# Graph layer with edge attention: softmax over edges, node update, residual add

A Trainium2 kernel in Tile, and a series of changes to it. Each change is traced through the code, then its result is given.

The kernel normalises 512 node rows, splits float32 operands into `F32R` high and low parts, and walks `plan`, sixteen steps of three-matmul products whose weight units are loaded one step ahead into sixteen `piece` slots. PE is under `tc.manual_schedule`, so its instructions keep code order; Tile orders the other engines by dependencies and slots. The host-side `clock`, `queue` and `later` decide where edge scores, `lower`, transposes, `softmax` and `spread` are placed between the product steps. Most products use the two `pd` PSUM slots, while `product_hh`, edge scores, row transposes and `spread` use the three `pe` slots. A running column maximum rescales `mat`, whose column sums normalise the result at the end; `general_path` runs when an index window is too wide.

## The inputs

The reference program's inputs, by name, type and shape:

~~~text
x: float32 [512, 1024]
src: int32 [8704]
dst: int32 [8704]
L0_gnn_W_hh: float32 [2048, 1024]
L0_gnn_b_hh: float32 [1024]
L0_gnn_W_oo: float32 [2048, 1024]
L0_gnn_b_oo: float32 [1024]
L0_gnn_W_ho: float32 [2048, 1024]
L0_gnn_b_ho: float32 [1024]
L0_gnn_W_a: float32 [1024, 1]
L0_gnn_b_a: float32 [1]
L0_gnn_W_hn: float32 [2048, 1024]
L0_gnn_b_hn: float32 [1024]
L0_gnn_W_on: float32 [2048, 1024]
L0_gnn_b_on: float32 [1024]
~~~

## The kernel

This version passes the check below.

~~~python
from collections import deque
from contextlib import ExitStack
import concourse.bass as bass
import concourse.tile as tile
from concourse import bass_isa, mybir
from concourse._compat import with_exitstack
from concourse.masks import make_identity
F32 = mybir.dt.float32
F32R = mybir.dt.float32r
BF16 = mybir.dt.bfloat16
F16 = mybir.dt.float16
I32 = mybir.dt.int32
AF = mybir.ActivationFunctionType
ALU = mybir.AluOpType
AX = mybir.AxisListType
PSUM = bass.MemoryType.PSUM
TCARGS = dict(schedule_with_timeline_sim=True)
LOW = -1.0e38
EPS = 1e-5
NPIECE = 16
LEAD = 1.2
MAT_AFTER = 14.0
EDGE_COST = 2.5
STEP = 0.648
UP = 2.0 ** 15
FIRST_POOL = (2,)
ZONE_POOL = [(1, 2, 3)] * 15
def layernorm_relu(nc, pool, xt, out, tag):
    P, D = xt.shape
    st = pool.tile([P, 2, 6], F32, name=f"{tag}_st")
    for c in range(2):
        nc.vector.bn_stats(out=st[:, c], in_=xt[:, c * (D // 2):(c + 1) * (D // 2)])
    mv = pool.tile([P, 2], F32, name=f"{tag}_mv")
    nc.vector.bn_aggr(out=mv, in_=st)
    v = pool.tile([P, 4], F32, name=f"{tag}_rs")
    nc.vector.tensor_scalar(v[:, 0:1], mv[:, 1:2], EPS, None, op0=ALU.add)
    nc.scalar.activation(v[:, 3:4], v[:, 0:1], AF.Sqrt)
    nc.vector.reciprocal(v[:, 1:2], v[:, 3:4])
    nc.vector.tensor_tensor(v[:, 2:3], v[:, 1:2], v[:, 1:2], ALU.mult)
    nc.vector.tensor_scalar(v[:, 2:3], v[:, 2:3], v[:, 0:1], -0.5, op0=ALU.mult, op1=ALU.mult)
    nc.vector.tensor_scalar(v[:, 2:3], v[:, 2:3], 1.5, v[:, 1:2], op0=ALU.add, op1=ALU.mult)
    nc.vector.tensor_scalar(v[:, 3:4], mv[:, 0:1], v[:, 2:3], -1.0, op0=ALU.mult, op1=ALU.mult)
    nc.scalar.activation(out, xt, AF.Relu, bias=v[:, 3:4], scale=v[:, 2:3])
def general_path(tc, x, src, dst, W, b, w_a, b_a, out):
    nc = tc.nc
    N, D = x.shape
    P = 128
    KD = D // P
    MT = N // P
    NT = src.shape[0] // P
    H = 512
    NH = D // H
    types = [("hh", 0, 2), ("oo", 2, 12), ("ho", 12, NT)]
    kinds = {}
    for t, lo, hi in types:
        for j in range(lo, hi):
            kinds[j] = t
    with ExitStack() as ctx:
        cp = ctx.enter_context(tc.tile_pool(name="ge_c", bufs=1))
        wp = ctx.enter_context(tc.tile_pool(name="ge_w", bufs=1))
        wk = ctx.enter_context(tc.tile_pool(name="ge_k", bufs=2))
        ps = ctx.enter_context(tc.tile_pool(name="ge_p", bufs=2, space=PSUM))
        pa = ctx.enter_context(tc.tile_pool(name="ge_a", bufs=1, space=PSUM))
        ident = cp.tile([P, P], F32, name="ge_ident")
        make_identity(nc, ident)
        ones = cp.tile([1, P], F32, name="ge_ones")
        nc.vector.memset(ones, 1.0)
        onec = cp.tile([P, 1], F32, name="ge_onec")
        nc.vector.memset(onec, 1.0)
        iota = cp.tile([P, N], F32, name="ge_iota")
        nc.gpsimd.iota(iota, pattern=[[1, N]], base=0, channel_multiplier=0,
                       allow_small_or_imprecise_dtypes=True)
        wab = cp.tile([P, D], F32, name="ge_wa")
        nc.sync.dma_start(out=wab, in_=w_a.rearrange("d o -> o d").to_broadcast([P, D]))
        bab = cp.tile([P, 1], F32, name="ge_ba")
        nc.sync.dma_start(out=bab, in_=b_a[None, :].to_broadcast([P, 1]))
        idx = {}
        for name, ap in (("s", src), ("d", dst)):
            row_i = wk.tile([NT, P], I32, name=f"ge_{name}ri")
            nc.sync.dma_start(out=row_i, in_=ap.rearrange("(j p) -> j p", p=P))
            row = wk.tile([NT, P], F32, name=f"ge_{name}r")
            nc.vector.tensor_copy(row, row_i)
            pt = ps.tile([P, H], F32, name="ge_mm")
            nc.tensor.transpose(pt[:, :NT], row, ident[:NT, :NT])
            f = cp.tile([P, NT], F32, name=f"ge_{name}f")
            nc.vector.tensor_copy(f, pt[:, :NT])
            i = cp.tile([P, NT], I32, name=f"ge_{name}i")
            nc.vector.tensor_copy(i, f)
            idx[name] = (f, i)
        src_f, src_i = idx["s"]
        dst_f, dst_i = idx["d"]
        h = cp.tile([P, MT, D], F32, name="ge_h")
        hT = cp.tile([P, KD, N], F32, name="ge_hT")
        for m in range(MT):
            xt = wk.tile([P, D], F32, name="ge_x")
            nc.sync.dma_start(out=xt, in_=x[m * P:(m + 1) * P])
            layernorm_relu(nc, wk, xt, h[:, m], "ge")
            for k in range(KD):
                pt = ps.tile([P, H], F32, name="ge_mm")
                nc.tensor.transpose(pt[:, :P], h[:, m, k * P:(k + 1) * P], ident)
                nc.scalar.copy(hT[:, k, m * P:(m + 1) * P], pt[:, :P])
        def half_product(lhsT, w_top, bias, put, ms):
            for n in range(NH):
                wt = wp.tile([P, KD, H], F32, name="ge_wt")
                nc.sync.dma_start(
                    out=wt, in_=w_top[:, n * H:(n + 1) * H].rearrange("(k p) n -> p k n", p=P))
                if bias is not None:
                    bt = wk.tile([1, H], F32, name="ge_bt")
                    nc.sync.dma_start(out=bt, in_=bias[None, n * H:(n + 1) * H])
                for m in ms:
                    pt = ps.tile([P, H], F32, name="ge_mm")
                    for k in range(KD):
                        nc.tensor.matmul(pt, lhsT[:, k, m * P:(m + 1) * P], wt[:, k], start=(k == 0),
                                         stop=(k == KD - 1 and bias is None))
                    if bias is not None:
                        nc.tensor.matmul(pt, ones, bt, start=False, stop=True)
                    put(m, n, pt)
        tabs = {}
        for t, _, _ in types:
            for part in range(2):
                tab = tc.dram_tile([N, D], F32, name=f"ge_t_{t}{part}")
                tabs[t, part] = tab
                def put(m, n, pt, tab=tab):
                    o = wk.tile([P, H], F32, name="ge_o")
                    nc.scalar.copy(o, pt)
                    nc.scalar.dma_start(out=tab[m * P:(m + 1) * P, n * H:(n + 1) * H], in_=o)
                half_product(hT, W[t][part * D:(part + 1) * D], b[t] if part else None, put, range(MT))
        L = cp.tile([P, NT], F32, name="ge_L")
        R = cp.tile([P, N], F32, name="ge_R")
        nc.vector.memset(R, LOW)
        for j in range(NT):
            a = wk.tile([P, D], F32, name="ge_ga")
            nc.gpsimd.indirect_dma_start(out=a, out_offset=None, in_=tabs[kinds[j], 0],
                                         in_offset=bass.IndirectOffsetOnAxis(ap=src_i[:, j:j + 1], axis=0))
            c = wk.tile([P, D], F32, name="ge_gb")
            nc.gpsimd.indirect_dma_start(out=c, out_offset=None, in_=tabs[kinds[j], 1],
                                         in_offset=bass.IndirectOffsetOnAxis(ap=dst_i[:, j:j + 1], axis=0))
            nc.vector.tensor_tensor(a, a, c, ALU.add)
            nc.vector.scalar_tensor_tensor(c, a, 0.0, wab, op0=ALU.max, op1=ALU.mult,
                                           accum_out=L[:, j:j + 1])
            nc.vector.tensor_tensor(L[:, j:j + 1], L[:, j:j + 1], bab, ALU.add)
            pen = wk.tile([P, N], F32, name="ge_pen")
            nc.vector.tensor_scalar(pen, iota, dst_f[:, j:j + 1], LOW, op0=ALU.not_equal, op1=ALU.mult)
            nc.vector.scalar_tensor_tensor(R, pen, L[:, j:j + 1], R, op0=ALU.add, op1=ALU.max)
        M = cp.tile([P, N], F32, name="ge_M")
        nc.gpsimd.partition_all_reduce(M, R, P, bass_isa.ReduceOp.max)
        nc.vector.tensor_scalar(M, M, LOW / 2, None, op0=ALU.max)
        mat_ps = pa.tile([P, MT, N], F32, name="ge_mat")
        for j in range(NT):
            pen = wk.tile([P, N], F32, name="ge_pen")
            nc.vector.tensor_scalar(pen, iota, dst_f[:, j:j + 1], LOW, op0=ALU.not_equal, op1=ALU.mult)
            nc.vector.scalar_tensor_tensor(pen, pen, L[:, j:j + 1], M, op0=ALU.add, op1=ALU.subtract)
            ex = wk.tile([P, N], F32, name="ge_ex")
            nc.scalar.activation(ex, pen, AF.Exp)
            oh = wk.tile([P, N], F32, name="ge_oh")
            nc.vector.tensor_scalar(oh, iota, src_f[:, j:j + 1], None, op0=ALU.is_equal)
            for s in range(MT):
                nc.tensor.matmul(mat_ps[:, s], oh[:, s * P:(s + 1) * P], ex, start=(j == 0), stop=(j == NT - 1))
        mat = cp.tile([P, MT, N], F32, name="ge_mats")
        for s in range(MT):
            nc.vector.tensor_copy(mat[:, s], mat_ps[:, s])
        rden = cp.tile([P, MT], F32, name="ge_rden")
        for m in range(MT):
            pt = ps.tile([P, H], F32, name="ge_mm")
            for s in range(MT):
                nc.tensor.matmul(pt[:, :1], mat[:, s, m * P:(m + 1) * P], onec, start=(s == 0), stop=(s == MT - 1))
            nc.vector.tensor_scalar(rden[:, m:m + 1], pt[:, :1], 0.5, None, op0=ALU.max)
        nc.vector.reciprocal(rden, rden)
        zT = cp.tile([P, KD, N], F32, name="ge_zT")
        for k in range(KD):
            pt = ps.tile([P, H], F32, name="ge_mm")
            for s in range(MT):
                nc.tensor.matmul(pt, h[:, s, k * P:(k + 1) * P], mat[:, s], start=(s == 0), stop=(s == MT - 1))
            nc.vector.tensor_copy(zT[:, k], pt)
        top = cp.tile([P, MT, D], F32, name="ge_top")
        for t, ms in (("hn", range(0, 1)), ("on", range(1, MT))):
            def put_top(m, n, pt):
                nc.scalar.copy(top[:, m, n * H:(n + 1) * H], pt)
            half_product(hT, W[t][:D], b[t], put_top, ms)
            def put_out(m, n, pt):
                cols = slice(n * H, (n + 1) * H)
                o = wk.tile([P, H], F32, name="ge_o")
                nc.vector.scalar_tensor_tensor(o, pt, rden[:, m:m + 1], top[:, m, cols],
                                               op0=ALU.mult, op1=ALU.add)
                xt = wk.tile([P, H], F32, name="ge_xo")
                nc.sync.dma_start(out=xt, in_=x[m * P:(m + 1) * P, cols])
                nc.vector.scalar_tensor_tensor(o, o, 0.0, xt, op0=ALU.max, op1=ALU.add)
                nc.scalar.dma_start(out=out[m * P:(m + 1) * P, cols], in_=o)
            half_product(zT, W[t][D:], None, put_out, ms)
def fast_path(tc, x, src, dst, W, b, w_a, b_a, out):
    nc = tc.nc
    N, D = x.shape
    P = 128
    KD = D // P
    MT = N // P
    NT = src.shape[0] // P
    H = 512
    NH = D // H
    WD = 64
    groups = [("hh", 0, 2)] + [("oo", 2 + 5 * i, 7 + 5 * i) for i in range(2)] + \
             [("ho", 12 + 7 * i, 19 + 7 * i) for i in range(8)]
    NG = len(groups)
    GM = 7
    first = {"hh": 0, "oo": 1, "ho": 3}
    BI = {t: i for i, t in enumerate(b)}
    ctx = ExitStack()
    with ctx:
        pool = lambda name, bufs, **k: ctx.enter_context(tc.tile_pool(name=name, bufs=bufs, **k))
        cp = pool("c", 1)
        wp = pool("w", NPIECE)
        rp = pool("raw", 3)
        big = pool("big", 1)
        pd = pool("pd", 2, space=PSUM)
        pe = pool("pe", 3, space=PSUM)
        h_tab = tc.dram_tile([N, D], F32, name="h_tab")
        top_tab = tc.dram_tile([N, D], F32, name="top_tab")
        dst_row = tc.dram_tile([NT, P], F16, name="dst_row")
        a_tab = {("ho", n): tc.dram_tile([N, H], F32, name=f"a_ho{n}") for n in range(NH)}
        a_oo = tc.dram_tile([N, D], F32, name="a_oo")
        for n in range(NH):
            a_tab["oo", n] = a_oo[:, n * H:(n + 1) * H]
        def load_unit(rows, on_pool, pool=None):
            his, los = [], []
            for i in range(KD // 2):
                raw = rp.tile([P, 2, H], F32, name="raw")
                nc.sync.dma_start(out=raw, in_=rows(i))
                hi = (pool or wp).tile([P, 2, H], F32R, name="piece")
                lo = (pool or wp).tile([P, 2, H], F32R, name="piece")
                nc.scalar.copy(hi, raw)
                eng = nc.gpsimd if i in on_pool else nc.vector
                eng.tensor_tensor(lo, raw, hi.bitcast(F32), ALU.subtract)
                his.append(hi)
                los.append(lo)
            return his, los
        def load_w(t, part, n, on_pool, pool=None):
            w = W[t][part * D:(part + 1) * D, n * H:(n + 1) * H].rearrange("(i k p) n -> i p k n", k=2, p=P)
            return load_unit(lambda i: w[i], on_pool, pool)
        def product(pt, lh, ll, unit, start=True, stop=True):
            his, los = unit
            for k in range(KD):
                s = start and k == 0
                nc.tensor.matmul(pt, lh(k), his[k // 2][:, k % 2], start=s, stop=False)
                nc.tensor.matmul(pt, lh(k), los[k // 2][:, k % 2], start=False, stop=False)
                nc.tensor.matmul(pt, ll(k), his[k // 2][:, k % 2], start=False, stop=(stop and k == KD - 1))
                yield STEP
        ctx.enter_context(tc.manual_schedule(engines={mybir.EngineType.PE}))
        xts = []
        for m in range(MT):
            xts.append(wp.tile([P, D], F32, name="piece"))
            nc.sync.dma_start(out=xts[m], in_=x[m * P:(m + 1) * P])
        rows = {}
        for name, ap in (("d", dst), ("s", src)):
            r = cp.tile([NT, P], I32, name=f"{name}_ri")
            nc.scalar.dma_start(out=r, in_=ap.rearrange("(j p) -> j p", p=P))
            rows[name] = r
        ident = cp.tile([P, P], F32, name="ident")
        make_identity(nc, ident)
        hTh = big.tile([P, KD, N], F32R, name="hTh")
        hTl = big.tile([P, KD, N], F32R, name="hTl")
        def ln_tile(m):
            h = wp.tile([P, D], F32, name="piece")
            layernorm_relu(nc, cp, xts[m], h, f"ln{m}")
            nc.scalar.dma_start(out=h_tab[m * P:(m + 1) * P], in_=h)
            return h
        def transpose_tile(m, h):
            for c in range(2):
                pt = pe.tile([P, 2, 4, P], F32, name="pe")[:, 0]
                for i in range(4):
                    nc.tensor.transpose(pt[:, i], h[:, (4 * c + i) * P:(4 * c + i + 1) * P], ident)
                hi = hTh[:, 4 * c:4 * c + 4, m * P:(m + 1) * P]
                nc.scalar.copy(hi, pt)
                nc.vector.tensor_tensor(hTl[:, 4 * c:4 * c + 4, m * P:(m + 1) * P], pt, hi.bitcast(F32), ALU.subtract)
        hs_nat = [ln_tile(0)]
        unit = {}
        unit["ho", 0, 0] = load_w("ho", 0, 0, FIRST_POOL)
        hs_nat += [ln_tile(m) for m in range(1, MT)]
        rf = {}
        for name in ("d", "s"):
            f = cp.tile([NT, P], F32, name=f"{name}_rf")
            nc.vector.tensor_copy(f, rows[name])
            rf[name] = f
        d16 = cp.tile([NT, P], F16, name="d16")
        nc.vector.tensor_copy(d16, rows["d"])
        nc.scalar.dma_start(out=dst_row, in_=d16)
        mnx = cp.tile([NT, 2], F32, name="mnx")
        nc.vector.tensor_reduce(mnx[:, 0:1], rf["d"], axis=AX.X, op=ALU.min)
        nc.vector.tensor_reduce(mnx[:, 1:2], rf["d"], axis=AX.X, op=ALU.max)
        pt = pd.tile([P, 4, P], F32, name="pd")
        nc.tensor.transpose(pt[:, 0, :NT], rf["d"], ident[:NT, :NT])
        nc.tensor.transpose(pt[:, 1, :NT], rf["s"], ident[:NT, :NT])
        for i in range(2):
            nc.tensor.matmul(pt[:, 2 + i, :NT], mnx[:, i:i + 1].to_broadcast([NT, P]), ident[:NT, :NT],
                             start=True, stop=True)
        dst_f = cp.tile([P, NT], F32, name="dst_f")
        nc.vector.tensor_copy(dst_f, pt[:, 0, :NT])
        src_f = cp.tile([P, NT], F32, name="src_f")
        nc.vector.tensor_copy(src_f, pt[:, 1, :NT])
        src_i = cp.tile([P, NT], I32, name="src_i")
        nc.vector.tensor_copy(src_i, src_f)
        mm = cp.tile([P, 2, NT], F32, name="mm")
        nc.vector.tensor_copy(mm, pt[:, 2:4, :NT])
        base = cp.tile([P, NG], F32, name="base")
        last = cp.tile([P, NG], F32, name="last")
        for t, g0, ng, j0, nt in (("hh", 0, 1, 0, 2), ("oo", 1, 2, 2, 5), ("ho", 3, 8, 12, 7)):
            v = mm[:, :, j0:j0 + ng * nt].rearrange("p a (g t) -> p a g t", t=nt)
            nc.vector.tensor_reduce(base[:, g0:g0 + ng], v[:, 0], axis=AX.X, op=ALU.min)
            nc.vector.tensor_reduce(last[:, g0:g0 + ng], v[:, 1], axis=AX.X, op=ALU.max)
        nc.vector.tensor_scalar(base, base, float(N - WD), None, op0=ALU.min)
        nc.vector.tensor_tensor(last, last, base, ALU.subtract)
        flag = cp.tile([P, 1], F32, name="flag")
        nc.vector.tensor_reduce(flag, last, axis=AX.X, op=ALU.max)
        nc.vector.tensor_scalar(flag, flag, float(WD), None, op0=ALU.is_ge)
        ints = cp.tile([1, NG + 1], I32, name="ints")
        nc.vector.tensor_copy(ints[:, :NG], base[0:1])
        nc.vector.tensor_copy(ints[:, NG:NG + 1], flag[0:1])
        flag_d = tc.dram_tile([1, 1], I32, name="flag_d")
        nc.scalar.dma_start(out=flag_d, in_=ints[:, NG:NG + 1])
        regs = [nc.values_load(ints[0:1, g:g + 1], engines=[mybir.EngineType.DVE, mybir.EngineType.Activation],
                               min_val=0, max_val=N - WD,
                               skip_runtime_bounds_check_because="the value is clamped to its range on chip")
                for g in range(NG)]
        rel = cp.tile([P, NT], F32, name="rel")
        for g, (t, j0, j1) in enumerate(groups):
            nc.vector.tensor_scalar(rel[:, j0:j1], dst_f[:, j0:j1], base[:, g:g + 1], None, op0=ALU.subtract)
        iota = cp.tile([P, WD], F32, name="iota")
        nc.gpsimd.iota(iota, pattern=[[1, WD]], base=0, channel_multiplier=0, allow_small_or_imprecise_dtypes=True)
        iota_n = cp.tile([P, N], F16, name="iota_n")
        nc.gpsimd.iota(iota_n, pattern=[[1, N]], base=0, channel_multiplier=0, allow_small_or_imprecise_dtypes=True)
        pmod = cp.tile([P, 1], F32, name="pmod")
        nc.gpsimd.iota(pmod, pattern=[[0, 1]], base=0, channel_multiplier=1, allow_small_or_imprecise_dtypes=True)
        over = cp.tile([P, 1], F32, name="over")
        nc.vector.tensor_scalar(over, pmod, float(WD), -float(WD), op0=ALU.is_ge, op1=ALU.mult)
        nc.vector.tensor_tensor(pmod, pmod, over, ALU.add)
        npwin = cp.tile([P, NG], F32, name="npwin")
        nc.vector.tensor_scalar(npwin, base, pmod, -1.0, op0=ALU.add, op1=ALU.mult)
        wab = cp.tile([P, D], F32, name="wab")
        nc.scalar.dma_start(out=wab, in_=w_a.rearrange("d o -> o d").to_broadcast([P, D]))
        bab = cp.tile([P, 1], F32, name="bab")
        nc.scalar.dma_start(out=bab, in_=b_a[None, :].to_broadcast([P, 1]))
        transpose_tile(0, hs_nat[0])
        NB = len(b)
        braw = rp.tile([NB, D], F32, name="raw")
        for t, i in BI.items():
            nc.scalar.dma_start(out=braw[i:i + 1], in_=b[t][None, :])
        bhl = cp.tile([WD, D], F32R, name="bhl")
        nc.vector.memset(bhl.bitcast(F32), 0.0)
        nc.scalar.copy(bhl[0:NB], braw)
        nc.vector.tensor_tensor(bhl[32:32 + NB], braw, bhl[0:NB].bitcast(F32), ALU.subtract)
        row32 = cp.tile([WD, 1], F32, name="row32")
        nc.vector.tensor_scalar(row32, pmod[0:WD], 32.0, -32.0, op0=ALU.is_ge, op1=ALU.mult)
        nc.vector.tensor_tensor(row32, row32, pmod[0:WD], ALU.add)
        sel = cp.tile([WD, NB, P], F32R, name="sel")
        for i in range(NB):
            nc.vector.tensor_scalar(sel[:, i], row32.to_broadcast([WD, P]), float(i), None, op0=ALU.is_equal)
        neg = cp.tile([P, P], F32R, name="neg")
        nc.vector.tensor_scalar(neg, ident, -1.0, None, op0=ALU.mult)
        def add_bias(pt, t, n, M=P, start=True, stop=False):
            nc.tensor.matmul(pt, sel[:, BI[t], :M], bhl[:, n * H:(n + 1) * H], start=start, stop=stop)
        M_row = cp.tile([P, N], F32, name="M_row")
        nc.vector.memset(M_row, LOW / 2)
        mat = cp.tile([P, MT, N], F32, name="mat")
        nc.gpsimd.memset(mat, 0.0)
        L = cp.tile([P, NH, NT], F32, name="L")
        nc.vector.memset(L[:, 1], 0.0)
        ectx = ExitStack()
        with ectx:
            epool = lambda name, bufs: ectx.enter_context(tc.tile_pool(name=name, bufs=bufs))
            ap_ = epool("A", 3)
            tp = epool("t", 1)
            NB_WIN = 8
            bp = epool("B", NB_WIN)
            made, left = [], {}
            hwp = epool("hw", 2)
            op = epool("o", 2)
            sp = epool("s", 1)
            qp = epool("q", 4)
            clock = {"pe": 0.0, "dve": 0.0}
            later, queue, bw, hw, ohT, ended, waiting = [], deque(), {}, {}, {}, set(), []
            def put_off(after, f):
                later.append((clock["pe"] + after, f))
            def take():
                f, cost = queue.popleft()
                clock["dve"] = max(clock["dve"], clock["pe"]) + cost
                f()
            def between():
                while True:
                    due = [x for x in later if x[0] <= clock["pe"]]
                    if due:
                        later.remove(due[0])
                        due[0][1]()
                    elif queue and clock["dve"] <= clock["pe"] + LEAD:
                        take()
                    else:
                        return
            def run(steps):
                for cost in steps:
                    clock["pe"] += cost
                    between()
            def windows(g0, ng, n):
                if g0 >= first["ho"] or n == 0:
                    lt = []
                    for s, hT in enumerate((hTh, hTl)):
                        w = hwp.tile([P, KD, P], F32R, name=f"hw{s}")
                        for i in range(ng):
                            nc.scalar.copy(w[:, :, i * WD:(i + 1) * WD],
                                           hT[:, :, bass.ds(regs[g0 + i], WD)].bitcast(F32))
                        lt.append(w)
                    hw[g0] = lt
                return hw[g0]
            def window_product(t, n, g0, ng):
                M = ng * WD
                lt = windows(g0, ng, n)
                pt = pd.tile([P, H], F32, name="pd")
                add_bias(pt[:M], t, n, M)
                yield from product(pt[:M], lambda k: lt[0][:, k, :M], lambda k: lt[1][:, k, :M], unit[t, 1, n],
                                   start=False)
                half = [slice(i * WD, (i + 1) * WD) for i in range(2)]
                for i in range(ng):
                    made.append((g0 + i, n))
                    while len(made) > NB_WIN and left[made[-1 - NB_WIN]] > 0:
                        take()
                    left[g0 + i, n] = groups[g0 + i][2] - groups[g0 + i][1]
                    w = bp.tile([P, H], F32R, name="bw")
                    nc.scalar.copy(w[half[i]], pt[half[i]])
                    bw[g0 + i, n] = w
                def lower(i):
                    w = bw[g0 + i, n]
                    nc.tensor.matmul(pt[:M], neg[half[i], :M], w[half[i]], start=False, stop=True,
                                     skip_group_check=True)
                    nc.scalar.copy(w[half[1 - i]], pt[half[i]])
                    if i + 1 < ng:
                        put_off(2.0, lambda: lower(i + 1))
                    else:
                        for g in range(g0, g0 + ng):
                            if t == "ho" or (t == "oo" and n == NH - 1):
                                push(g, n)
                put_off(2.0, lambda: lower(0))
            def table_product(t, n, m):
                pt = pd.tile([P, H], F32, name="pd")
                yield from product(pt, lambda k: hTh[:, k, m * P:(m + 1) * P], lambda k: hTl[:, k, m * P:(m + 1) * P],
                                   unit[t, 0, n])
                o = tp.tile([P, H], F32, name="to")
                nc.scalar.copy(o, pt)
                nc.sync.dma_start(out=a_tab[t, n][m * P:(m + 1) * P], in_=o)
            def top_product(t, n, m):
                pt = pd.tile([P, H], F32, name="pd")
                add_bias(pt, t, n)
                yield from product(pt, lambda k: hTh[:, k, m * P:(m + 1) * P], lambda k: hTl[:, k, m * P:(m + 1) * P],
                                   unit[t, 0, n], start=False)
                o = tp.tile([P, H], F32, name="to")
                nc.scalar.copy(o, pt)
                nc.sync.dma_start(out=top_tab[m * P:(m + 1) * P, n * H:(n + 1) * H], in_=o)
            def onehot_T(g, j, n):
                t, j0, j1 = groups[g]
                if (g, n) not in ohT:
                    k = (j1 - j0) * P
                    r = op.tile([P, GM * P], F16, name="dstb", bufs=1)
                    nc.sync.dma_start(out=r[:, :k], in_=dst_row[j0:j1].rearrange("(o j) p -> o (j p)", o=1)
                                      .to_broadcast([P, k]))
                    o = op.tile([P, GM * P], F32R, name="ohT")
                    nc.scalar.activation(r[:, :k], r[:, :k], AF.Abs, bias=npwin[:, g:g + 1])
                    nc.scalar.activation(o[:, :k], r[:, :k], AF.Relu, bias=1.0, scale=-1.0)
                    ohT[g, n] = o
                return ohT[g, n][:, (j - j0) * P:(j - j0 + 1) * P]
            def score(pt, cols, j, n):
                nc.vector.scalar_tensor_tensor(pt, pt, 0.0, wab[:, cols], op0=ALU.max, op1=ALU.mult,
                                               accum_out=L[:, n, j:j + 1])
            def gather(a, tab, j):
                nc.gpsimd.indirect_dma_start(out=a, out_offset=None, in_=tab,
                                             in_offset=bass.IndirectOffsetOnAxis(ap=src_i[:, j:j + 1], axis=0))
            def edges_ho(pair, n):
                a = ap_.tile([P, 2, H], F32, name="A")
                pt = pe.tile([P, 2, H], F32, name="pe")
                for i, (g, j) in enumerate(pair):
                    gather(a[:, i], a_tab["ho", n], j)
                for i, (g, j) in enumerate(pair):
                    nc.tensor.matmul(pt[:, i], onehot_T(g, j, n), bw[g, n], start=True, stop=True)
                    left[g, n] -= 1
                clock["pe"] += 0.43
                nc.vector.tensor_tensor(pt, pt, a, ALU.add)
                for i, (g, j) in enumerate(pair):
                    score(pt[:, i], slice(n * H, (n + 1) * H), j, n)
            def edges_oo(g, j):
                a = ap_.tile([P, 2, H], F32, name="A")
                pt = pe.tile([P, 2, H], F32, name="pe")
                gather(a.rearrange("p k n -> p (k n)"), a_oo, j)
                for n in range(NH):
                    nc.tensor.matmul(pt[:, n], onehot_T(g, j, 0), bw[g, n], start=True, stop=True)
                    left[g, n] -= 1
                clock["pe"] += 0.43
                nc.vector.tensor_tensor(pt, pt, a, ALU.add)
                score(pt.rearrange("p k n -> p (k n)"), slice(0, D), j, 0)
            def product_hh(n):
                pt = pe.tile([P, 2, H], F32, name="pe")
                for j in range(2):
                    e = slice(j * P, (j + 1) * P)
                    yield from product(pt[:, j], lambda k: hs[0][k // 4][:, k % 4, e],
                                       lambda k: hs[1][k // 4][:, k % 4, e], unit["hh", 0, n], stop=False)
                    nc.tensor.matmul(pt[:, j], onehot_T(0, j, 0), bw[0, n], start=False, stop=True)
                    left[0, n] -= 1
                for j in range(2):
                    score(pt[:, j], slice(n * H, (n + 1) * H), j, n)
                clock["dve"] += 1.2
                if n == NH - 1:
                    finish(0)
            def softmax(g):
                t, j0, j1 = groups[g]
                nt = j1 - j0
                win = bass.ds(regs[g], WD)
                Lg = sp.tile([P, GM], F32, name="Lg")
                nc.vector.scalar_tensor_tensor(Lg[:, :nt], L[:, 0, j0:j1], bab, L[:, 1, j0:j1], op0=ALU.add, op1=ALU.add)
                pen = sp.tile([P, GM, WD], F32, name="pen")
                nc.vector.tensor_tensor(pen[:, :nt], iota[:, None, :].to_broadcast([P, nt, WD]),
                                        rel[:, j0:j1, None].to_broadcast([P, nt, WD]), ALU.not_equal)
                T = sp.tile([P, GM, WD], F32, name="T", bufs=2)
                for i in range(nt):
                    nc.scalar.activation(T[:, i], pen[:, i], AF.Identity, bias=Lg[:, i:i + 1], scale=LOW)
                mx = sp.tile([P, WD], F32, name="mx")
                nc.vector.tensor_reduce(mx, T[:, :nt].rearrange("p t w -> p w t"), axis=AX.X, op=ALU.max)
                mg = sp.tile([P, WD], F32, name="mg")
                nc.gpsimd.partition_all_reduce(mg, mx, P, bass_isa.ReduceOp.max)
                nc.vector.tensor_tensor(mg, mg, M_row[:, win], ALU.max)
                fac = sp.tile([P, WD], F32, name="fac", bufs=2)
                nc.vector.tensor_tensor(fac, M_row[:, win], mg, ALU.subtract)
                nc.scalar.activation(fac, fac, AF.Exp)
                nc.vector.tensor_copy(M_row[:, win], mg)
                nc.vector.tensor_tensor(T[:, :nt], T[:, :nt], mg[:, None, :].to_broadcast([P, nt, WD]), ALU.subtract)
                nc.scalar.activation(T[:, :nt], T[:, :nt], AF.Exp)
                parts = sp.tile([P, GM, 2, WD], F16, name="parts", bufs=2)
                nc.scalar.activation(parts[:, :nt, 0], T[:, :nt], AF.Copy, scale=UP)
                nc.vector.scalar_tensor_tensor(parts[:, :nt, 1], T[:, :nt], UP, parts[:, :nt, 0],
                                               op0=ALU.mult, op1=ALU.subtract)
                oh = []
                for j in range(j0, j1):
                    o = qp.tile([P, N], F16, name="oh", bufs=GM)
                    nc.vector.tensor_scalar(o, iota_n, src_f[:, j:j + 1], None, op0=ALU.is_equal)
                    oh.append(o)
                return oh, parts, fac
            def spread(g, oh, parts, fac):
                t, j0, j1 = groups[g]
                nt = j1 - j0
                win = bass.ds(regs[g], WD)
                pt = pe.tile([P, 2, MT, 2 * WD], F32, name="pe")[:, 0]
                for s in range(MT):
                    for i in range(nt):
                        nc.tensor.matmul(pt[:, s], oh[i][:, s * P:(s + 1) * P],
                                         parts[:, i].rearrange("p k w -> p (k w)"), start=(i == 0), stop=(i == nt - 1))
                mw = mat[:, :, win]
                nc.vector.tensor_tensor(mw, mw, fac[:, None, :].to_broadcast([P, MT, WD]), ALU.mult)
                for i in range(2):
                    nc.vector.tensor_tensor(mw, mw, pt[:, :, i * WD:(i + 1) * WD], ALU.add)
                clock["pe"] += 0.066 * MT * nt
            def finish(g):
                args = softmax(g)
                put_off(MAT_AFTER, lambda: spread(g, *args))
            def push(g, n):
                t, j0, j1 = groups[g]
                for j in range(j0, j1):
                    if t == "oo":
                        queue.append((lambda g=g, j=j: edges_oo(g, j), 2.3))
                        continue
                    waiting.append((g, j))
                    if len(waiting) == 2:
                        queue.append((lambda p=tuple(waiting), n=n: edges_ho(p, n), EDGE_COST))
                        if n == NH - 1:
                            for q, _ in waiting:
                                if q not in ended and (q < g or j == j1 - 1):
                                    ended.add(q)
                                    queue.append((lambda q=q: finish(q), 5.5))
                        waiting.clear()
                if t == "oo":
                    queue.append((lambda g=g: finish(g), 4.5))
            def hh_sources():
                hsrc, out_ = [], ([], [])
                for j in range(2):
                    hg = ap_.tile([P, D], F32, name="A")
                    gather(hg, h_tab, j)
                    hsrc.append(hg)
                for c in range(2):
                    for s in range(2):
                        out_[s].append(hwp.tile([P, 4, 2 * P], F32R, name=f"hw{s}"))
                def transpose(c, j):
                    pt = pe.tile([P, 2, 4, P], F32, name="pe")[:, 0]
                    for k in range(4):
                        nc.tensor.transpose(pt[:, k], hsrc[j][:, (4 * c + k) * P:(4 * c + k + 1) * P], ident)
                    hi = out_[0][c][:, :, j * P:(j + 1) * P]
                    nc.scalar.copy(hi, pt)
                    nc.vector.tensor_tensor(out_[1][c][:, :, j * P:(j + 1) * P], pt, hi.bitcast(F32), ALU.subtract)
                for i in range(4):
                    put_off(5.0 + 1.5 * i, lambda i=i: transpose(i // 2, i % 2))
                return out_
            plan = [("ho", 0, 0), ("ho", 1, 0), ("ho", 0, 1), ("oo", 0, 0), ("ho", 1, 1), ("oo", 0, 1),
                    ("oo", 1, 0), ("oo", 1, 1), ("hh", 1, 0), ("hh", 1, 1), ("hn", 0, 0), ("hh", 0, 0),
                    ("hh", 0, 1), ("on", 0, 0), ("hn", 0, 1), ("on", 0, 1)]
            hu = None
            for i, (t, part, n) in enumerate(plan):
                if i == 9:
                    hs = hh_sources()
                if i + 1 < len(plan):
                    unit[plan[i + 1]] = load_w(*plan[i + 1], ZONE_POOL[i])
                    clock["dve"] += 1.14 * (4 - len(ZONE_POOL[i]))
                else:
                    hu = load_unit(lambda i: h_tab[i * P:(i + 1) * P].rearrange("p (k n) -> p k n", k=2), (1, 3))
                if t in ("hn", "on"):
                    for m in (range(0, 1) if t == "hn" else range(1, MT)):
                        run(top_product(t, n, m))
                elif t == "hh" and part == 0:
                    run(product_hh(n))
                elif part == 0:
                    for m in range(MT):
                        if i == 0 and m + 1 < MT:
                            put_off(STEP * 5.5, lambda m=m: transpose_tile(m + 1, hs_nat[m + 1]))
                        run(table_product(t, n, m))
                else:
                    ng = sum(1 for g in groups if g[0] == t)
                    for g0 in range(0, ng, 2):
                        run(window_product(t, n, first[t] + g0, min(2, ng - g0)))
            while queue or later:
                clock["pe"] += 0.5
                between()
        fp = ctx.enter_context(tc.tile_pool(name="f", bufs=3))
        mp = ctx.enter_context(tc.tile_pool(name="m", bufs=1))
        w2 = ctx.enter_context(tc.tile_pool(name="w2", bufs=8))
        bot = {}
        for n in range(NH):
            bot["hn", n] = load_w("hn", 1, n, (1, 3))
            bot["on", n] = load_w("on", 1, n, (1, 3), w2)
        matr = ([], [])
        for s in range(MT):
            hi = mp.tile([P, N], F32R, name=f"mh{s}")
            lo = mp.tile([P, N], F32R, name=f"ml{s}")
            nc.scalar.copy(hi, mat[:, s])
            nc.vector.tensor_tensor(lo, mat[:, s], hi.bitcast(F32), ALU.subtract)
            matr[0].append(hi)
            matr[1].append(lo)
        onec = cp.tile([P, 1], F32, name="onec")
        nc.vector.memset(onec, 1.0)
        rden = cp.tile([P, MT], F32, name="rden")
        pt = pd.tile([P, MT, 2], F32, name="pd")
        for m in range(MT):
            for s in range(MT):
                nc.tensor.matmul(pt[:, m, :1], mat[:, s, m * P:(m + 1) * P], onec, start=(s == 0), stop=(s == MT - 1))
        nc.vector.tensor_scalar(rden, pt[:, :, 0], UP / 2, None, op0=ALU.max)
        nc.vector.reciprocal(rden, rden)
        zTh = big.tile([P, KD, N], F32R, name="hTh")
        zTl = big.tile([P, KD, N], F32R, name="hTl")
        for k in range(KD):
            pt = pd.tile([P, H], F32, name="pd")
            cols = slice((k % 4) * P, (k % 4 + 1) * P)
            for s in range(MT):
                hh, hl = hu[0][s][:, k // 4, cols], hu[1][s][:, k // 4, cols]
                nc.tensor.matmul(pt, hh, matr[0][s], start=(s == 0), stop=False)
                nc.tensor.matmul(pt, hh, matr[1][s], start=False, stop=False)
                nc.tensor.matmul(pt, hl, matr[0][s], start=False, stop=(s == MT - 1))
            nc.scalar.copy(zTh[:, k], pt)
            nc.vector.tensor_tensor(zTl[:, k], pt, zTh[:, k].bitcast(F32), ALU.subtract)
        def end(m, n, pt):
            cols = slice(n * H, (n + 1) * H)
            tt = fp.tile([P, H], F32, name="tt")
            nc.sync.dma_start(out=tt, in_=top_tab[m * P:(m + 1) * P, cols])
            xt = fp.tile([P, H], F32, name="xt")
            nc.sync.dma_start(out=xt, in_=x[m * P:(m + 1) * P, cols])
            nc.vector.scalar_tensor_tensor(tt, pt, rden[:, m:m + 1], tt, op0=ALU.mult, op1=ALU.add)
            nc.vector.scalar_tensor_tensor(tt, tt, 0.0, xt, op0=ALU.max, op1=ALU.add)
            nc.sync.dma_start(out=out[m * P:(m + 1) * P, cols], in_=tt)
        pts = [t[:, i] for t in (pe.tile([P, 2, H], F32, name="pe") for _ in range(2)) for i in range(2)]
        for k in range(KD):
            for m in range(MT):
                his, los = bot["hn" if m == 0 else "on", 0]
                zh, zl = zTh[:, k, m * P:(m + 1) * P], zTl[:, k, m * P:(m + 1) * P]
                nc.tensor.matmul(pts[m], zh, his[k // 2][:, k % 2], start=(k == 0), stop=False)
                nc.tensor.matmul(pts[m], zh, los[k // 2][:, k % 2], start=False, stop=False)
                nc.tensor.matmul(pts[m], zl, his[k // 2][:, k % 2], start=False, stop=(k == KD - 1))
        for m in range(MT):
            end(m, 0, pts[m])
        for m in range(MT):
            pt = pd.tile([P, H], F32, name="pd")
            run(product(pt, lambda k: zTh[:, k, m * P:(m + 1) * P], lambda k: zTl[:, k, m * P:(m + 1) * P],
                    bot["hn" if m == 0 else "on", 1]))
            end(m, 1, pt)
    return flag_d
@with_exitstack
def gnn_kernel(ctx, tc, x, src, dst, W_hh, b_hh, W_oo, b_oo, W_ho, b_ho, W_a, b_a, W_hn, b_hn, W_on, b_on, out):
    W = {"hh": W_hh, "oo": W_oo, "ho": W_ho, "hn": W_hn, "on": W_on}
    b = {"hh": b_hh, "oo": b_oo, "ho": b_ho, "hn": b_hn, "on": b_on}
    flag_d = fast_path(tc, x, src, dst, W, b, W_a, b_a, out)
    nc = tc.nc
    fc = ctx.enter_context(tc.tile_pool(name="flag", bufs=1))
    fl = fc.tile([1, 1], I32, name="fl")
    nc.sync.dma_start(out=fl, in_=flag_d)
    wide = nc.values_load(fl[0:1, 0:1], min_val=0, max_val=1,
                          skip_runtime_bounds_check_because="the value is a comparison's")
    with tc.If(wide != 0):
        general_path(tc, x, src, dst, W, b, W_a, b_a, out)
_INS = ["x", "src", "dst", "L0_gnn_W_hh", "L0_gnn_b_hh", "L0_gnn_W_oo", "L0_gnn_b_oo", "L0_gnn_W_ho", "L0_gnn_b_ho",
        "L0_gnn_W_a", "L0_gnn_b_a", "L0_gnn_W_hn", "L0_gnn_b_hn", "L0_gnn_W_on", "L0_gnn_b_on"]
_OUTS = [((512, 1024), "float32")]
def kernel(**inputs):
    import numpy as _np
    import concourse.bacc as _bacc
    from concourse.bass_utils import run_bass_kernel_spmd as _run
    nc = _bacc.Bacc("TRN2", target_bir_lowering=False, num_devices=1)
    arrays, args = {}, []
    for name in _INS:
        a = _np.ascontiguousarray(inputs[name])
        n = f"in_{name}_dram"
        args.append(nc.dram_tensor(n, a.shape, mybir.dt.from_np(a.dtype), kind="ExternalInput").ap())
        arrays[n] = a
    for i, (shape, dt) in enumerate(_OUTS):
        args.append(nc.dram_tensor(f"out_{i}_dram", shape, mybir.dt.from_np(_np.dtype(dt)),
                                   kind="ExternalOutput").ap())
    with tile.TileContext(nc, **TCARGS) as tc:
        gnn_kernel(tc, *args)
    if not nc.is_finalized():
        nc.finalize()
    r = _run(nc, [arrays], core_ids=[0])
    return r.results[0]["out_0_dram"]
~~~

## The check

Each version is built for the chip and then run in the instruction-level simulator with its race detector on. The run must end, and the outputs must be finite and agree with the reference within bounds. A version can fail by a data race (a PSUM bank conflict among them), a semaphore race, a deadlock, NaN or inf, wrong values, a read of memory that it has not written, or a refusal by the build. The simulator fills memory that was never written with NaN and refuses most reads of bytes that still belong to an earlier tile. Tile gives a tile its slot at its first write; tiles of one tag take their slots in the order in which the code first writes them, while other ready work may be reordered; a deadlock over slots is found when the kernel is built.

## Change 1, to the kernel above

~~~diff
--- before.py
+++ after.py
@@ -389,27 +389,24 @@
                         later.remove(due[0])
                         due[0][1]()
                     elif queue and clock["dve"] <= clock["pe"] + LEAD:
-                        take()
+                        f, cost = queue.popleft()
+                        clock["dve"] = max(clock["dve"], clock["pe"]) + cost
+                        f()
                     else:
                         return
             def run(steps):
                 for cost in steps:
                     clock["pe"] += cost
                     between()
-            def windows(g0, ng, n):
-                if g0 >= first["ho"] or n == 0:
-                    lt = []
-                    for s, hT in enumerate((hTh, hTl)):
-                        w = hwp.tile([P, KD, P], F32R, name=f"hw{s}")
-                        for i in range(ng):
-                            nc.scalar.copy(w[:, :, i * WD:(i + 1) * WD],
-                                           hT[:, :, bass.ds(regs[g0 + i], WD)].bitcast(F32))
-                        lt.append(w)
-                    hw[g0] = lt
-                return hw[g0]
             def window_product(t, n, g0, ng):
                 M = ng * WD
-                lt = windows(g0, ng, n)
+                lt = []
+                for s, hT in enumerate((hTh, hTl)):
+                    w = hwp.tile([P, KD, P], F32R, name=f"hw{s}")
+                    for i in range(ng):
+                        nc.scalar.copy(w[:, :, i * WD:(i + 1) * WD],
+                                       hT[:, :, bass.ds(regs[g0 + i], WD)].bitcast(F32))
+                    lt.append(w)
                 pt = pd.tile([P, H], F32, name="pd")
                 add_bias(pt[:M], t, n, M)
                 yield from product(pt[:M], lambda k: lt[0][:, k, :M], lambda k: lt[1][:, k, :M], unit[t, 1, n],
~~~

The helper `windows` is inlined into `window_product`, so each call copies fresh `hw0` and `hw1` windows, the second `oo` and `hh` halves included, and `between` spells out `take`. Two things are to be checked: whether every extra `hw0`/`hw1` window and the `out_` tiles of `hh_sources` get one of two slots without PE waiting on its own later matmuls, and whether `between` still advances `queue` and `clock` as `take` does.

`hw0` is first written by eight `ho` windows, then `oo` 0, `oo` 1, `hh` 0, `hh` 1, then `out_` for `c` 0 and 1; `hw1` has the same list. `hh_sources` calls `tile()` before `hh` 1's window, but a slot goes with the first write: the window's `nc.scalar.copy` is coded before step 9's first yield, and the transposes are put off 5.0 or more.

With `epool("hw", 2)` each tile waits for the one two places earlier. `oo` 1 needs step 4 done, `hh` 0 step 6, `hh` 1 step 7, the `c` 0 tile step 8, all earlier on PE. The `c` 1 tile needs `hh` 1's 24 matmuls of step 9. PE does not need that copy before step 11: the transposes write a `pe` tile and the window's matmuls a `pd` tile.

In `between` the three lines pop the left item, set `clock["dve"]` to the larger clock plus `cost`, and call `f`, which is the body of `take`. `queue` and `clock` are changed in place, so both advance identically.

Verdict: it passes the check.

Result: the version passed the check.

## Change 2, to the kernel above

~~~diff
--- before.py
+++ after.py
@@ -573,12 +573,12 @@
             def hh_sources():
                 hsrc, out_ = [], ([], [])
                 for j in range(2):
-                    hg = ap_.tile([P, D], F32, name="A")
+                    hg = rp.tile([P, D], F32, name="raw")
                     gather(hg, h_tab, j)
                     hsrc.append(hg)
                 for c in range(2):
                     for s in range(2):
-                        out_[s].append(hwp.tile([P, 4, 2 * P], F32R, name=f"hw{s}"))
+                        out_[s].append(wp.tile([P, 4, 2 * P], F32R, name="piece"))
                 def transpose(c, j):
                     pt = pe.tile([P, 2, 4, P], F32, name="pe")[:, 0]
                     for k in range(4):
@@ -587,14 +587,14 @@
                     nc.scalar.copy(hi, pt)
                     nc.vector.tensor_tensor(out_[1][c][:, :, j * P:(j + 1) * P], pt, hi.bitcast(F32), ALU.subtract)
                 for i in range(4):
-                    put_off(5.0 + 1.5 * i, lambda i=i: transpose(i // 2, i % 2))
+                    put_off(4.0 + 2 * i, lambda i=i: transpose(i // 2, i % 2))
                 return out_
             plan = [("ho", 0, 0), ("ho", 1, 0), ("ho", 0, 1), ("oo", 0, 0), ("ho", 1, 1), ("oo", 0, 1),
-                    ("oo", 1, 0), ("oo", 1, 1), ("hh", 1, 0), ("hh", 1, 1), ("hn", 0, 0), ("hh", 0, 0),
-                    ("hh", 0, 1), ("on", 0, 0), ("hn", 0, 1), ("on", 0, 1)]
+                    ("oo", 1, 0), ("oo", 1, 1), ("hh", 1, 0), ("hh", 1, 1), ("hh", 0, 0), ("hh", 0, 1),
+                    ("hn", 0, 0), ("on", 0, 0), ("hn", 0, 1), ("on", 0, 1)]
             hu = None
             for i, (t, part, n) in enumerate(plan):
-                if i == 9:
+                if i == 6:
                     hs = hh_sources()
                 if i + 1 < len(plan):
                     unit[plan[i + 1]] = load_w(*plan[i + 1], ZONE_POOL[i])
@@ -618,6 +618,7 @@
             while queue or later:
                 clock["pe"] += 0.5
                 between()
+            print("FREE", tile.free_sbuf_bytes_per_partition(tc), clock)
         fp = ctx.enter_context(tc.tile_pool(name="f", bufs=3))
         mp = ctx.enter_context(tc.tile_pool(name="m", bufs=1))
         w2 = ctx.enter_context(tc.tile_pool(name="w2", bufs=8))
~~~

`hh_sources` takes its tiles from `raw` and `piece` instead of `A` and `hw0`/`hw1`, runs at step 6 with respaced transposes, the `hh` products precede `hn`, and a print is added. Two things are to be checked: whether the sixteen `piece` slots serve the units and four long-lived `out_` tiles without a circular wait, and whether `load_w` can proceed while both `hg` tiles occupy `raw`.

Step 6's unit and the load for step 7 fill 16 `piece` slots. `transpose(0, 0)`, put off 4.0, adds two `out_` tiles, which take the slots freed by `k` 0 and 1 of step 6. In step 7 the unit, those two and the next load make 18, so the last pair waits for `k` 0 and 1 of step 7. `transpose(1, 0)` makes 20 and waits for `k` 2 and 3.

PE does not wait for that copy: the transpose ends in one of three `pe` slots, and PE goes on to `k` 2 and 3, which write `pd`. From step 8 through step 11 each load's last four tiles wait, for their slots, only for matmuls of the current step, ordered before the step that reads them. The 10.0 delay ends inside steps 6 to 9, which add 4 x 5.184 before step 10 reads `hs`.

The `hg` tiles hold two of three `raw` slots. The third serves each load in turn: DMA, `nc.scalar.copy`, subtract, release. No `raw` tile needs a slot that a transpose must free, and the transposes free the other two.

Verdict: it passes the check.

Result: the version passed the check.

## Change 3, to the kernel above

~~~diff
--- before.py
+++ after.py
@@ -573,12 +573,12 @@
             def hh_sources():
                 hsrc, out_ = [], ([], [])
                 for j in range(2):
-                    hg = ap_.tile([P, D], F32, name="A")
+                    hg = rp.tile([P, D], F32, name="raw")
                     gather(hg, h_tab, j)
                     hsrc.append(hg)
                 for c in range(2):
                     for s in range(2):
-                        out_[s].append(hwp.tile([P, 4, 2 * P], F32R, name=f"hw{s}"))
+                        out_[s].append(wp.tile([P, 4, 2 * P], F32R, name="piece"))
                 def transpose(c, j):
                     pt = pe.tile([P, 2, 4, P], F32, name="pe")[:, 0]
                     for k in range(4):
@@ -618,6 +618,7 @@
             while queue or later:
                 clock["pe"] += 0.5
                 between()
+            print("FREE", tile.free_sbuf_bytes_per_partition(tc), clock)
         fp = ctx.enter_context(tc.tile_pool(name="f", bufs=3))
         mp = ctx.enter_context(tc.tile_pool(name="m", bufs=1))
         w2 = ctx.enter_context(tc.tile_pool(name="w2", bufs=8))
~~~

`hh_sources` takes its gathered rows from `raw` and its transposed halves from `piece` instead of `A` and `hw0`/`hw1`, with `plan` and the delays unchanged, and a print is added. Two things are to be checked: whether the `out_` tiles and the units loaded around them obtain `piece` slots without a circular wait through PE order, and whether `load_w` can proceed while both `hg` tiles occupy `raw`.

Step 9's unit holds eight `piece` slots, and the load for step 10 takes the eight freed by step 8. `transpose(0, 0)`, put off 5.0, comes at the eighth yield (8 x 0.648 = 5.184), so its two `out_` tiles take the slots of `k` 0 and 1 of step 9. In step 10 the unit, those two and the load for step 11 make 18: the last pair waits for `k` 0 and 1 of step 10. `transpose(1, 0)` makes 20 and waits for `k` 2 and 3.

PE does not wait for that copy. The transpose ends in one of three `pe` slots, and PE's next matmuls write a `pd` tile and free the pair. The last delay, 9.5, ends before step 11 reads `hs`, since steps 9 and 10 add 10.368. In steps 11 and 12 each load's last four tiles wait for the current step's matmuls.

The `hg` tiles hold two of three `raw` slots. The third passes through a load's four tiles: DMA, `nc.scalar.copy`, subtract, release. None of these needs a `raw` slot that a transpose must free, and `transpose(1, 0)` and `transpose(1, 1)` return the other two.

Verdict: it passes the check.

Result: the version passed the check.

## Change 4, on top of change 2

~~~diff
--- before.py
+++ after.py
@@ -540,7 +540,7 @@
                 t, j0, j1 = groups[g]
                 nt = j1 - j0
                 win = bass.ds(regs[g], WD)
-                pt = pe.tile([P, 2, MT, 2 * WD], F32, name="pe")[:, 0]
+                pt = pd.tile([P, MT, 2 * WD], F32, name="pd")
                 for s in range(MT):
                     for i in range(nt):
                         nc.tensor.matmul(pt[:, s], oh[i][:, s * P:(s + 1) * P],
@@ -573,7 +573,7 @@
             def hh_sources():
                 hsrc, out_ = [], ([], [])
                 for j in range(2):
-                    hg = rp.tile([P, D], F32, name="raw")
+                    hg = ap_.tile([P, D], F32, name="A")
                     gather(hg, h_tab, j)
                     hsrc.append(hg)
                 for c in range(2):
~~~

`spread` takes its PSUM tile from the two-slot `pd` instead of `pe`, and the `hg` tiles of `hh_sources` come from `A` instead of `raw`. Two things are to be checked: whether a `pd` slot for `spread` can always be released by PE work ordered before it, pending `lower` calls included, and whether the edge gathers can proceed while both `hg` tiles occupy `A`.

`spread` can be called from `between` in the middle of a product whose own `pt` is a `pd` tile, and a two-group window keeps its `pt` until `lower(1)`. By `clock["pe"]`, `finish(5)` runs at 145.53 in step 6, so its `spread` is due at 159.53. `oo` (1, 1) ends at 156.54. Its `lower(0)` runs at 159.13, after `k` 3 of `hh` (1, 0), and puts `lower(1)` off to 161.13. The yield after `k` 4 reaches 159.78, and `spread` is issued.

Its `pd` tile then needs a third slot of two. One belongs to `oo` (1, 1), freed by the `lower(1)` matmul and copy; the other to `hh` (1, 0), with `k` 5 to 7 and its `lower(0)` outstanding. All of these stand after `spread` on PE, which keeps code order, so PE waits for its own later work. The seven `oh` tiles stay held, and the next `softmax` stops.

In `A` both `hg` tiles were released by the transposes of step 7. Edge tiles fill it only because PE stands still.

Verdict: it deadlocks.

Result: the version deadlocked.

~~~text
DeadlockException: Deadlock detected!
Tile oh_2373 (needed by I-2374, InstTensorScalarPtr from kernel.py::536) is waiting for a slot of tag 'oh' (without tag= or offset=, a tile's tag is its name) of pool 'q' (bufs=7); all of that tag's slots are held by oh_2102, oh_2104, oh_2106, oh_2108, oh_2110, oh_2112, oh_2114.
Tile dstb_2976 (needed by I-2977, InstDMACopy from kernel.py::458) is waiting for a slot of tag 'dstb' (without tag= or offset=, a tile's tag is its name) of pool 'o' (bufs=1); all of that tag's slots are held by dstb_2676.
Tile pd_2313 (needed by I-2314, InstMatmult from kernel.py::546) is waiting for a slot of tag 'pd' (without tag= or offset=, a tile's tag is its name) of pool 'pd' (bufs=2); all of that tag's slots are held by pd_2179, pd_2294.
[cut]
~~~
